# A change to a kernel

A Trainium2 kernel in Tile. Each change is traced through the code before it is run; then its result is given, and at the end why.

## The inputs

From the reference program:

~~~python
kernel_name = 'mk_perceiver_d4_seqx_r4_4fa2cb'
~~~

The reference program's inputs, by name, type and shape:

~~~text
x: float32 [2, 256, 256]
ctx_1024: float32 [2, 4096, 256]
mask_BxS2_ik0: int32 [2, 4096]
L0_xattn_q_w: float32 [256, 256]
L0_xattn_q_b: float32 [256]
L0_xattn_k_w: float32 [256, 256]
L0_xattn_k_b: float32 [256]
L0_xattn_v_w: float32 [256, 256]
L0_xattn_v_b: float32 [256]
L0_attn_w_down_q: float32 [128, 256]
L0_attn_w_down_kv: float32 [128, 256]
L0_attn_w_up_q: float32 [1024, 128]
L0_attn_w_up_k: float32 [1024, 128]
L0_attn_w_up_v: float32 [1024, 128]
L0_attn_w_out: float32 [256, 1024]
L0_attn_ln_scale: float32 [256]
L0_attn_ln_bias: float32 [256]
L0_ffn_w1: float32 [1024, 256]
L0_ffn_conv_w: float32 [1024, 1, 3]
L0_ffn_conv_b: float32 [1024]
L0_ffn_w2: float32 [256, 1024]
L1_xattn_Wq: float32 [256, 256]
L1_xattn_Wk: float32 [256, 256]
L1_xattn_Wv: float32 [256, 256]
L1_xattn_Wo: float32 [256, 256]
L1_attn_Wq: float32 [256, 256]
L1_attn_Wk: float32 [256, 256]
L1_attn_Wv: float32 [256, 256]
L1_attn_Wu: float32 [256, 256]
L1_attn_bu: float32 [256]
L1_ffn_gate_w: float32 [256, 16]
L1_ffn_gate_b: float32 [16]
L1_ffn_shared_wg: float32 [256, 128]
L1_ffn_shared_wu: float32 [256, 128]
L1_ffn_shared_wd: float32 [128, 256]
L1_ffn_experts_wg: float32 [16, 256, 128]
L1_ffn_experts_wu: float32 [16, 256, 128]
L1_ffn_experts_wd: float32 [16, 128, 256]
L2_attn_norm_w: float32 [256]
L2_attn_Wq: float32 [256, 1024]
L2_attn_Wkv: float32 [256, 2048]
L2_attn_Wout: float32 [1024, 256]
L2_attn_Wg: float32 [256, 16]
L2_ffn_W_r: float32 [256, 256]
L2_ffn_W_k: float32 [256, 256]
L2_ffn_W_v: float32 [256, 256]
L2_ffn_mu_r: float32 [256]
L2_ffn_mu_k: float32 [256]
L3_xattn_Wq: float32 [256, 256]
L3_xattn_Wk: float32 [256, 256]
L3_xattn_Wv: float32 [256, 256]
L3_xattn_Wp: float32 [256, 256]
L3_xattn_focusing_factor: float32 []
L3_attn_Wqkv: float32 [256, 768]
L3_attn_bqkv: float32 [768]
L3_attn_Wout: float32 [256, 256]
L3_attn_bout: float32 [256]
L3_ffn_wqkv: float32 [2, 256, 1536]
L3_ffn_q_scale: float32 [2, 64]
L3_ffn_k_scale: float32 [2, 64]
L3_ffn_wo: float32 [2, 512, 256]
L3_ffn_ln_g: float32 [2, 256]
L3_ffn_ln_b: float32 [2, 256]
L3_ffn_w1: float32 [2, 256, 1364]
L3_ffn_b1: float32 [2, 1364]
L3_ffn_w2: float32 [2, 682, 256]
L3_ffn_b2: float32 [2, 256]
~~~

## The kernel

This version passes the check below. Parts that the changes do not touch are left out, as marked.

~~~python
# ... lines 1 to 3 stand in the diff
import concourse.tile as tile
from concourse import mybir
from concourse.masks import make_identity
F32 = mybir.dt.float32
BF16 = mybir.dt.bfloat16
I32 = mybir.dt.int32
AF = mybir.ActivationFunctionType
ALU = mybir.AluOpType
AX = mybir.AxisListType
P = 128
NB = 2
S = 256
T = NB * S
NT = T // P
D = 256
ND = D // P
NK = 4096
KC = 512
NKC = NK // KC
H = 16
DH = D // H
HP = 32
NC16 = H * HP // P
NHALF = NC16 // 2
VH = DH + 1
VW = (H - 1) * VH + HP
NG = P // HP
HID = 682
NHC = -(-HID // P)
NEG = -1e30
# ... lines 34 to 46 left out
        for n, shape in (("b1", (2, 6)), ("b2", (2,)), ("lg", (2,)), ("lb", (2,)), ("scales", (4,)))
# ... lines 48 to 51 left out
class Net:
    def __init__(self, tc, ctx, ins, out):
        self.tc, self.nc, self.ins, self.out = tc, tc.nc, ins, out
        self.psum, self.temp, self.bufs = None, None, {}
# ... lines 56 to 59 left out
        self.small = pool("small", bufs=6)
        self.constants()
    @contextmanager
    def banks(self, mm=2, sc=2, acc=2):
        assert mm + 2 * sc + acc <= 8
        with self.tc.tile_pool(name="psum", space=bass.MemoryType.PSUM, reuse_waits="tile") as pool:
            before = self.psum, self.bufs
            self.psum, self.bufs = pool, dict(mm=mm, sc=sc, acc=acc)
            yield
            self.psum, self.bufs = before
    @contextmanager
    def stage(self):
        with self.banks(), self.tc.tile_pool(name="temp", bufs=2, reuse_waits="tile") as self.temp:
            yield
    def bank(self, tag, name):
        shape = [P, 2, 512] if tag == "sc" else [P, 512]
        return self.psum.tile(shape, F32, tag=tag, name=name, bufs=self.bufs[tag])
    def mm(self, name="mm"):
        return self.bank("mm", name)
    def sc(self, name="sc"):
        return self.bank("sc", name)
    def acc(self, name="acc"):
# ... lines 82 to 89 stand in the diff
    def load(self, *names):
        nc = self.nc
        t = self.weights.tile([P, 2048], F32, tag="w", name=f"w_{names[0]}")
        at, parts = 0, []
        for name in names:
            src = self.ins[name]
            n = int(np.prod(src.shape[1:]))
            letters = "abcde"[: len(src.shape) - 1]
            flat = src
            view = t[:, at : at + n]
            if len(letters) > 1:
                flat = src.rearrange(f"p {' '.join(letters)} -> p ({' '.join(letters)})")
                sizes = {c: s for c, s in zip(letters, src.shape[1:])}
                view = view.rearrange(f"p ({' '.join(letters)}) -> p {' '.join(letters)}", **sizes)
            nc.sync.dma_start(out=t[:, at : at + n], in_=flat)
            parts.append(view)
            at += n
        assert at <= 2048, (names, at)
        return parts[0] if len(parts) == 1 else parts
    def vec(self, name, pool=None):
        if pool is None:
# ... lines 111 to 121 left out
        t = pool.tile(list(src.shape), F32, name=f"c_{name}", tag=f"c_{name}")
        self.nc.sync.dma_start(out=t, in_=src)
        return t
    def constants(self):
        nc, const = self.nc, self.const
        c = lambda shape, name, dtype=F32: const.tile(shape, dtype, name=name, tag=name)
        self.x = self.new_x()
        nc.sync.dma_start(out=self.x, in_=self.ins["xT"])
        self.vectors = c([P, sum(int(np.prod(v)) for v in VECTORS.values())], "vectors")
        self.ident = c([P, P], "ident")
        make_identity(nc, self.ident)
        self.ident16 = c([P, P], "ident16", BF16)
        nc.vector.tensor_copy(self.ident16, self.ident)
        self.ones = c([P, P], "ones")
        nc.gpsimd.memset(self.ones, 1.0)
        self.share = c([P, P], "share")
        nc.gpsimd.memset(self.share, 1.0 / D)
        self.eps5 = c([P, 1], "eps5")
        nc.gpsimd.memset(self.eps5, 1e-5)
# ... lines 141 to 146 stand in the diff
        part = self.small.tile(shape, BF16, tag=f"part{x.shape[1:]}", name="part", bufs=2)
        rest = self.small.tile(shape, F32, tag=f"rest{x.shape[1:]}", name="rest", bufs=2)
        for i in range(2):
            of = rest if i else x
            nc.vector.tensor_copy(part, of)
            nc.vector.tensor_copy(outs[:, i, ..., :n], part)
            nc.vector.tensor_tensor(rest, of, part, ALU.subtract)
        nc.vector.tensor_copy(outs[:, 2, ..., :n], rest)
    def inverses(self, a, ps=None):
        ps = self.mm("sums") if ps is None else ps
        for qt in range(2):
            self.matmuls(ps[:, qt * NG : (qt + 1) * NG], [(a[:, qt * P : (qt + 1) * P], self.den)])
        r = self.small.tile([P, 2, NG], F32, tag="inverses", name="inverses", bufs=2)
        self.nc.vector.reciprocal(r, ps[:, : 2 * NG].rearrange("p (q g) -> p q g", g=NG))
        return r
    def to_heads(self, r, ps=None):
        ps = self.mm("den") if ps is None else ps
        for qt in range(2):
            for g in range(NG):
                self.nc.tensor.matmul(
                    ps[g * HP : (g + 1) * HP, qt * P : (qt + 1) * P],
# ... lines 168 to 173 left out
    def copy(self, out, in_):
        self.nc.any.tensor_copy(out, in_)
# ... lines 176 to 208 left out
        ps = self.acc("rstd_ps")
# ... lines 210 to 238 left out
    def project(self, w, chunks, m):
        ps = self.mm("proj")
        self.matmuls(ps, [(w[:, d, m * P : (m + 1) * P], c) for d, c in enumerate(chunks)])
        return ps
    def add_projection(self, x, w, chunks, bias=None, more=(), pool=None):
# ... lines 244 to 256 left out
    def self_attention(self, work, qT, kT, v_of, oT, mask=None, causal=False, gates=None, before=None, negated=None):
        nc = self.nc
        HR = P // 2
        items = [(c, b, qt) for c in range(qT.shape[1]) for b in range(NB) for qt in range(2)]
        state, pTs, os = {}, {}, {}
        def scores(n):
            c, b, qt = items[n]
            nk = (qt + 1) * P if causal else S
            q0 = b * S + qt * P
            sc = self.sc("scores")
            for j in range(2):
                rows = slice(j * HR, (j + 1) * HR)
                nc.tensor.matmul(
                    sc[:, j, :nk],
                    lhsT=qT[rows, c, q0 : q0 + P],
                    rhs=kT[rows, c, b * S : b * S + nk],
                    start=True,
                    stop=True,
                )
            top = self.sm(2, name="top")
            p = work.tile([P, 2, S], F32, tag="p", name="p", bufs=5)
            if mask is None:
                nc.vector.tensor_reduce(top, sc[:, :, :nk], AX.X, ALU.max, negate=True)
            else:
                for j in range(2):
                    nc.vector.tensor_tensor_reduce(
                        p[:, j, :nk],
                        sc[:, j, :nk],
                        mask[:, qt, :nk],
                        -1.0 if negated is None else negated(b * 2 + qt, c * 2 + j),
                        -NEG,
                        ALU.add,
                        ALU.min,
                        top[:, j : j + 1],
                    )
            r = self.sm(2, name="r")
            for j in range(2):
                nc.scalar.activation(
                    p[:, j, :nk],
                    sc[:, j, :nk] if mask is None else p[:, j, :nk],
                    AF.Exp,
                    bias=top[:, j : j + 1],
                    scale=1.0 if mask is None else -1.0,
                    accum_out=r[:, j : j + 1],
                )
            state[n] = p, r
# ... lines 303 to 311 left out
        def transpose(n):
            c, b, qt = items[n]
            p, _ = state.pop(n)
# ... lines 315 to 326 left out
        def weigh(n):
            c, b, _ = items[n]
            o, pT = self.acc("o"), pTs.pop((c, b))
            for j in range(2):
                for kt in range(2):
                    q0 = kt * P if causal else 0
                    nc.tensor.matmul(
                        o[j * HR : (j + 1) * HR, q0:S],
                        lhsT=v_of(b * 2 + kt, c * 2 + j),
                        rhs=pT[:, j, kt, q0:],
                        start=kt == 0,
                        stop=kt == 1,
                    )
            nc.vector.tensor_copy(oT[:, c, b * S : (b + 1) * S], o[:, :S])
# ... lines 341 to 355 left out
    def context_attention(self, x, q_bias, k_bias, v_bias, wq, wk, values, layer, alive=None, block=None):
        tc = self.tc
        by_program = {mybir.EngineType.PE, mybir.EngineType.DVE, mybir.EngineType.Activation}
        with tc.tile_pool(name="xa", bufs=1, reuse_waits="tile") as big, tc.tile_pool(name="xa_ctx", bufs=2, reuse_waits="tile") as cpool:
            a = ContextAttention(self, layer, big, cpool, (wk, k_bias), v_bias)
            if layer == 0:
                self.nc.sync.dma_start(out=self.vectors, in_=self.ins["vectors"])
                self.context_constants()
                self.focus = Focus(self)
            a.wv, wo = values()
            if block is not None:
                with tc.manual_schedule(engines={mybir.EngineType.PE}), self.stage():
                    x = block(x, a.begin(3))
            with tc.manual_schedule(engines=by_program):
                return self.attend_to_context(a, x, q_bias, wq, wo, alive)
    def attend_to_context(self, a, x, q_bias, wq, wo, alive):
        tc = self.tc
        with self.stage():
            norm = self.center(self.halves(x))
            if not a.begun:
                a.beginning = a.begin(2)
# ... lines 377 to 383 stand in the diff
        ):
            a.attend(vpool, ppool, fpool)
        with self.stage():
            return a.give_back(x, wo)
    def context_constants(self):
        nc, const = self.nc, self.const
        c = lambda shape, name, dtype=F32: const.tile(shape, dtype, name=name, tag=name)
        NR = NB * NKC
        self.den = c([P, NG], "den")
        nc.vector.tensor_copy(self.den, self.ident.rearrange("p (g r) -> p g r", r=HP)[:, :, DH])
        self.key_masks = self.tc.dram_tile([2, NR, KC], F32, name="key_masks")
        with self.tc.tile_pool(name="mask", bufs=1, reuse_waits="tile") as tmp:
            mi = tmp.tile([NR, KC], I32, name="mask_i", tag="mask_i")
            nc.sync.dma_start(out=mi, in_=self.ins["mask"])
            mf = tmp.tile([NR, KC], F32, name="mask_f", tag="mask_f")
            nc.vector.tensor_copy(mf, mi)
            masks = tmp.tile([NR, 2, KC], F32, name="masks", tag="masks")
# ... lines 401 to 405 left out
    def find_alive(self):
# ... lines 407 to 409 left out
        for b in range(NB):
            for sign, base in ((1, -b * NKC), (-1, b * NKC + NKC - 1)):
                nc.gpsimd.affine_select(
# ... lines 413 to 416 left out
                    fill=0.0,
# ... lines 418 to 421 left out
        ps = self.mm("alive_ps")
# ... lines 423 to 438 left out
        nc.vector.tensor_reduce(scale, src, AX.X, ALU.max, apply_absolute_value=True)
# ... lines 440 to 449 left out
    def quantize_weights(self, work, w, total, n, engine):
        nc = self.nc
        ps = self.mm("w_mean")
# ... lines 453 to 457 left out
        for at in range(0, 2048, 1024):
            part = w[:, at : at + 1024]
# ... lines 460 to 481 left out
def run(steps, n=None):
    for _ in steps if n is None else zip(range(n), steps):
        pass
class Focus:
    def __init__(self, net):
        self.net, self.nc = net, net.nc
        const, nc = net.const, net.nc
        src = net.ins["L3x_wk"]
        self.wk = const.tile(list(src.shape), F32, name="f_wk", tag="f_wk")
# ... lines 491 to 498 left out
        self.kc = [const.tile([P, ND, D + 1], F32, name=f"kc{b}", tag=f"kc{b}") for b in range(NB)]
    def magnitudes(self, pool, y, total, t, ps, scales=(1.0, -0.01)):
# ... lines 501 to 505 left out
    def weigh(self, y, total, factor):
        nc = self.nc
        top, norm = (self.net.sm(NT, name=n, tag=n) for n in ("f_top", "f_norm"))
        nc.scalar.activation(y, y, AF.Ln, bias=self.eps)
        ready = self.net.sm(1, name="ready", tag="ready")
        nc.scalar.activation(ready, self.eps, AF.Exp)
        nc.gpsimd.tensor_scalar(y, y, self.power[:, 0:1], 1.0, ALU.mult, ALU.mult)
        yield
        nc.vector.tensor_reduce(top, y, AX.X, ALU.max, negate=True)
        yield
        for t in range(NT):
            nc.scalar.activation(
                y[:, t, :], y[:, t, :], AF.Exp, bias=top[:, t : t + 1], accum_out=norm[:, t : t + 1]
            )
            if t % 2:
                yield
        nc.vector.tensor_tensor(factor, total[:, 0, :], total[:, 1, :], ALU.add)
        nc.vector.tensor_scalar(factor, factor, 1.0 / D, 1e-6, ALU.mult, ALU.add)
        nc.vector.reciprocal(norm, norm)
        nc.vector.tensor_tensor(factor, factor, norm, ALU.mult)
# ... lines 526 to 553 left out
        nc, net = self.nc, self.net
# ... lines 555 to 577 left out
    def start(self, b, pool):
        self.b, self.pool, self.chunks, self.ctx, self.weighing, self.taken = b, pool, [], [], [], []
        self.loads = iter([(kc, i) for kc in range(NKC) for i in range(2)])
        self.tokens = pool.tile([P, NT, D + 1], F32, name="f_tok", tag="f_tok", bufs=1)
# ... lines 582 to 584 left out
    def load(self):
        KH = KC // 2
        kc, i = next(self.loads, (None, None))
        if kc is None:
            return
        ctx = self.pool.tile([P, ND, KH], F32, name="f_ctx", tag="f_ctx", bufs=2)
        self.nc.sync.dma_start(out=ctx, in_=self.net.ins["ctxT"][self.b, kc, :, :, i * KH : (i + 1) * KH])
        self.ctx.append(ctx)
    def load_tokens(self):
        kc = next(self.token_loads, None)
        if kc is not None:
            src = self.net.ins["ctx"][self.b, kc * KC : (kc + 1) * KC].rearrange("(t p) d -> p t d", p=P)
            self.nc.sync.dma_start(out=self.tokens[:, :, :D], in_=src)
    def project(self, kc, first, n=1):
        net, nc = self.net, self.nc
        if first == 0:
            y = self.pool.tile([P, NT, D], F32, name="fy", tag="fy", bufs=3)
            total = net.sm(2, NT, name="f_total", tag="f_total")
            factor = net.sm(NT, name="f_factor", tag="f_factor")
            self.chunks.append((y, total, factor))
            self.weighing.append(self.weigh(y, total, factor))
            if kc == 0:
                self.load_tokens()
        ps = net.mm("f_ps")
        y, total, factor = self.chunks[kc]
        for i in range(n):
            t = first + i
            if t % 2 == 0:
# ... lines 613 to 638 stand in the diff
    PER = 16
    LAG = 2
    KEY_TILES = 14
    VALUE_TILES = 11
    def __init__(self, net, layer, big, cpool, keys, v_bias):
        self.net, self.nc, self.layer, self.cpool = net, net.nc, layer, cpool
        (self.wk, self.k_bias), self.v_bias = keys, v_bias
        tile = lambda shape, name: big.tile(shape, F32, name=f"xa_{name}", tag=name)
        self.queries = tile([P, NB, NC16, S], "q")
# ... lines 648 to 652 left out
        self.key_tiles = [tile([P, KC], f"k{i}") for i in range(self.KEY_TILES)]
# ... lines 654 to 656 left out
        self.mx, self.weights, self.values, self.value_ctx, self.key_ctx = {}, {}, {}, {}, []
        self.key_loads = iter([(b, kc) for b, _ in self.UNITS for kc in range(0, NKC, 2)])
        self.value_loads = iter([(b, kc, k2) for b in range(NB) for kc in range(NKC) for k2 in range(2)])
        self.load_keys_ctx()
    def fill_key_tiles(self, first, last):
        for t in self.key_tiles[first:last]:
            self.nc.scalar.copy(t, self.net.ones[:, 0:1].to_broadcast([P, KC]))
    def begin(self, n):
        self.begun = n
        if self.layer > 0:
# ... lines 667 to 673 stand in the diff
        by_batch = lambda ap: ap.rearrange("p (b s) -> p b s", b=NB)
        self.q_bias, self.alive = q_bias, alive
        pair = net.sc("q_ps")
        chunks = net.mm("q_ps"), net.mm("q_ps"), pair[:, 0], pair[:, 1]
        def project(c, copied=True):
            net.matmuls(chunks[c], [(wq[:, d, c * P : (c + 1) * P], of) for d, of in enumerate(norm.chunks)])
            if copied:
                nc.scalar.copy(self.queries[:, :, c], by_batch(chunks[c]))
        project(0, copied=False)
        net.measure(norm)
        project(1)
        project(2)
        ps = net.widen(norm.rstd)
        nc.scalar.copy(self.wide, ps)
        project(3)
        nc.vector.tensor_tensor(self.q[0], chunks[0][:, :S], self.wide[:, :S], ALU.mult)
        self.add_bias(nc.vector, 0, 0)
        nc.scalar.copy(self.queries[:, 1, 0], chunks[0][:, S:])
    def add_bias(self, engine, b, c):
        of, bias = self.queries[:, b, c], self.q_bias[:, c : c + 1]
        if self.alive is None:
            engine.tensor_scalar(of, of, bias, 1.0, ALU.add, ALU.mult)
        else:
            engine.tensor_scalar(of, of, bias, self.alive[:, b : b + 1], ALU.add, ALU.mult)
# ... lines 698 to 702 left out
    def give_back(self, x, wo):
        new = self.net.new_x()
        for m in range(ND):
            ps = self.net.mm("proj")
            for b in range(NB):
                self.net.matmuls(
                    ps[:, b * S : (b + 1) * S],
                    [(wo[:, c, m * P : (m + 1) * P], self.q[b * NC16 + c]) for c in range(NC16)],
                )
# ... lines 712 to 757 stand in the diff
                self.weighings.setdefault(g + behind, []).append(kc)
            logs.add(g + 1)
# ... lines 760 to 808 stand in the diff
                at += 1
# ... lines 810 to 816 stand in the diff
        focus = net.focus
        self.vpool, self.ppool = vpool, ppool
        for _ in range(4):
            self.load_values_ctx()
        focus.start(self.layer, fpool)
        fills = self.plan()
        n = len(self.UNITS)
        ready = net.sm(1, name="ready", tag="ready")
        nc.scalar.activation(ready, net.eps5, AF.Exp)
# ... lines 826 to 854 stand in the diff
        b, kc = next(self.key_loads, (None, None))
        if b is None:
            return
        pair = []
        for i in range(2):
            ctx = self.cpool.tile([P, ND, KC], F32, name=f"ctx_k{i}", tag=f"ctx_k{i}", bufs=1)
# ... lines 861 to 888 stand in the diff
            mask = net.key_masks[self.layer, b * NKC + kc + i]
            nc.sync.dma_start(out=rows[:, DH + 1], in_=mask.unsqueeze(0).to_broadcast([NG, KC]))
            for g in range(NG):
                at = i * HR + g * DH
                nc.sync.dma_start(out=k[g * HP : g * HP + DH, :], in_=dense[at : at + DH, :])
    def load_values_ctx(self):
        b, kc, k2 = next(self.value_loads, (None, None, None))
        if b is None:
            return
        KH = KC // 2
# ... lines 899 to 926 stand in the diff
        nc.vector.tensor_tensor(out, self.weighed, self.net.to_heads(self.inverses), ALU.mult)
# ... lines 928 to 934 stand in the diff
        if n == 0:
            self.mx[u] = self.net.small.tile([P, 2, NG, NKC], F32, tag="mx", name="mx", bufs=2)
        k, mx = self.key_tiles[(u * NKC + kc) % self.KEY_TILES], self.mx[u]
        banks, parts = self.net.four("s1")
        for i in range(NG):
            rows = slice(i * HP, (i + 1) * HP)
            nc.tensor.matmul(
                banks[i],
                lhsT=self.q[u][rows, qt * P : (qt + 1) * P],
                rhs=k[rows, :],
# ... lines 945 to 952 stand in the diff
                nc.vector.tensor_reduce(top, mx[:, qt], AX.X, ALU.max, negate=True)
    def scores(self, u, n):
        nc = self.nc
        kc, k2 = n // 2, n % 2
        k = self.key_tiles[(u * NKC + kc) % self.KEY_TILES]
        banks, parts = self.net.four("s2")
        for kk in range(2):
            at = slice((2 * k2 + kk) * P, (2 * k2 + kk + 1) * P)
            for i in range(NG):
                rows = slice(i * HP, (i + 1) * HP)
                nc.tensor.matmul(
                    banks[i][:, kk * S : (kk + 1) * S],
                    lhsT=k[rows, at],
                    rhs=self.q[u][rows, :],
                    start=True,
                    stop=True,
                )
        self.weights[u, n] = p = self.ppool.tile([P, NG, 2 * S], F32, name="p", tag="p", bufs=2)
        for i, sc in parts:
            nc.scalar.activation(p[:, i : i + sc.shape[1], :], sc, AF.Exp, scale=DH**-0.5)
    def weigh(self, u, n):
# ... lines 974 to 995 stand in the diff
    return net.context_attention(x, qb, kb, vb, wq, wk, lambda: net.load("L0x_wv", "L0x_wo"), 0)
def l0_attn(net, x):
    nc, tc = net.nc, net.tc
    wdq, wdkv, wuv = net.load("L0a_wdq", "L0a_wdkv", "L0a_wuv")
    wuq, wuqs = net.load("L0a_wuq", "L0a_wuqs")
    wuk, wuks = net.load("L0a_wuk", "L0a_wuks")
    wout = net.load("L0a_wout")
    g, be = net.vec("L0a_g"), net.vec("L0a_b")
    norm = net.center(net.halves(x), gamma=g)
    net.measure(norm, again=net.eps5)
    NCH = 8
    with tc.tile_pool(name="l0a", bufs=1, reuse_waits="tile") as big, tc.tile_pool(name="l0a_w", bufs=2, reuse_waits="tile") as work:
        cos, sin = net.vec("rope_cos", big), net.vec("rope_sin", big)
        lat, downs = [], (wdq, wdkv)
        bias = net.acc("beta_ps")
        for i, w in enumerate(downs):
            net.matmuls(bias[:, i : i + 1], [(w[:, d, :], be[:, d : d + 1]) for d in range(ND)])
        beta = big.tile([P, 2], F32, name="beta", tag="beta")
        nc.vector.tensor_copy(beta, bias[:, :2])
        made = [net.project(w, norm.chunks, 0) for w in downs]
        wide = net.widened(norm.rstd)
        for i, ps in enumerate(made):
# ... lines 1018 to 1045 left out
        net.quantized = [net.load("L0f_w1"), net.load("L0f_w2")]
        totals = []
        def add_up(c):
            if c >= NCH - 2:
                totals.append(big.tile([P, 1], F32, name=f"w_abs{c}", tag=f"w_abs{c}"))
                w = net.quantized[c - NCH + 2].rearrange("p a b -> p (a b)")
                nc.vector.tensor_reduce(totals[-1], w, AX.X, ALU.add, apply_absolute_value=True)
# ... lines 1053 to 1062 left out
def l0_ffn(net, x, between):
# ... lines 1064 to 1067 left out
    with tc.tile_pool(name="l0f", bufs=1, reuse_waits="tile") as big, tc.tile_pool(name="l0f_w", bufs=2, reuse_waits="tile") as work:
# ... lines 1069 to 1119 left out
def l0_ffn_and_l1_xattn(net, x):
    wq, wk = net.load("L1x_wq", "L1x_wk")
    wv, wo = net.load("L1x_wv", "L1x_wo")
# ... lines 1123 to 1126 left out
def small_attention(net, x, wq, wk, wv, wo, scale, qb=None, kb=None, vb=None, ob=None, window=None):
    by_program = {mybir.EngineType.PE, mybir.EngineType.DVE, mybir.EngineType.Activation}
    with net.tc.manual_schedule(engines=by_program):
        with net.tc.tile_pool(name="sa", bufs=1, reuse_waits="tile") as big, net.tc.tile_pool(name="sa_w", bufs=1, reuse_waits="tile") as work:
            a = SmallAttention(net, big, work, scale, vb, window)
            with net.banks(mm=1, sc=3, acc=1), net.tc.tile_pool(name="temp", bufs=2, reuse_waits="tile") as net.temp:
# ... lines 1133 to 1135 left out
class SmallAttention:
    UNITS = [(b, c) for b in range(NB) for c in range(NC16)]
    def __init__(self, net, big, work, scale, v_bias, window):
        self.net, self.nc, self.work, self.scale, self.v_bias = net, net.nc, work, scale, v_bias
# ... lines 1140 to 1150 left out
        self.weights, self.weighed = {}, {}
    def project(self, norm, wq, wk, wv, q_bias, k_bias):
        net, nc, hc = self.net, self.nc, norm.chunks
# ... lines 1154 to 1162 left out
        heads = self.v[:, :, : H * VH].rearrange("p t (h e) -> p t h e", e=VH)[:, :, :, :DH]
        def values(t2):
# ... lines 1165 to 1169 left out
            for t in range(2):
# ... lines 1171 to 1173 left out
                else:
                    bias = self.v_bias.rearrange("p (h e) -> p h e", e=DH)
# ... lines 1176 to 1212 left out
    def both(self, name, rows_of, columns_of):
        nc = self.nc
        pairs = [self.net.sc(name) for _ in range(2)]
# ... lines 1216 to 1234 left out
    def keys(self, u):
        b, c = self.UNITS[u]
        return self.k[:, c, b * S : (b + 1) * S]
    def first_scores(self, u):
        tops = self.tops[u % 2].rearrange("p q (h e) -> p h q e", e=HP)
        for i, sc in enumerate(self.both("s1", self.q[u], self.keys(u))):
            self.nc.vector.tensor_reduce(
                tops[:, 2 * i : 2 * i + 2, :, DH],
                sc.rearrange("p h (q k) -> p h q k", q=2),
                AX.X,
                ALU.max,
                negate=True,
            )
    def shift_queries(self, u, ps):
        for qt in range(2):
            self.nc.tensor.transpose(ps[:, qt * P : (qt + 1) * P], self.tops[u % 2][:, qt, :], self.net.ident)
        self.nc.vector.tensor_tensor(self.q[u], self.q[u], ps[:, :S], ALU.add)
    def scores(self, u):
        self.weights[u] = []
        for sc in self.both("s2", self.keys(u), self.q[u]):
            p = self.work.tile([P, 2, 2 * S], F32, name="p", tag="p", bufs=6)
            self.nc.scalar.activation(p, sc, AF.Exp, scale=self.scale)
            self.weights[u].append(p)
    def weigh(self, u):
        nc = self.nc
        b, c = self.UNITS[u]
        self.acc = acc = self.net.acc("attn_acc")
        ps = self.weights.pop(u)
        for kt in range(2):
            for i in range(NG):
                at = (c * NG + i) * VH
                nc.tensor.matmul(
                    acc[i * HP : (i + 1) * HP, :S],
                    lhsT=self.v[:, b * 2 + kt, at : at + HP],
                    rhs=ps[i // 2][:, i % 2, kt * S : (kt + 1) * S],
                    start=kt == 0,
                    stop=kt == 1,
                )
        self.weighed[u] = self.work.tile([P, S], F32, name="a", tag="a", bufs=3)
        nc.scalar.copy(self.weighed[u], acc[:, :S])
    def normalize(self, u, ps):
        nc, a = self.nc, self.weighed.pop(u)
        b, c = self.UNITS[u]
        den = self.net.to_heads(self.inverses, ps)
        nc.vector.tensor_tensor(self.oT[:, c, b * S : (b + 1) * S], a, den, ALU.mult)
def l1_attn(net, x):
    wq, wk = net.load("L1a_wq", "L1a_wk")
    wv, wo = net.load("L1a_wv", "L1a_wo")
    ob, kb = net.vec("L1a_ob"), net.vec("row16")
    return small_attention(net, x, wq, wk, wv, wo, 1.0 / 16.0, kb=kb, ob=ob)
def l1_ffn(net, x):
# ... lines 1286 to 1291 left out
    with (
        tc.manual_schedule(engines={mybir.EngineType.PE, mybir.EngineType.DVE}),
        tc.tile_pool(name="l1f", bufs=1, reuse_waits="tile") as big,
        tc.tile_pool(name="l1f_w", bufs=2, reuse_waits="tile") as work,
    ):
# ... lines 1297 to 1299 left out
        parts = big.tile([P, NT, R3], F32, name="parts", tag="parts")
# ... lines 1301 to 1308 left out
        ps = net.mm("gate_ps")
# ... lines 1310 to 1325 left out
        sc = next(shared)
# ... lines 1327 to 1333 left out
        first = work.tile([P, T], F32, tag="shared", name="shared", bufs=1)
# ... lines 1335 to 1337 left out
        weights, made, taken = {}, {}, {-1: first}
        def start(e):
            if e >= E:
                return
            if e % 2 == 0:
                pair = net.load(*(f"L1f_e{w}{e + i}" for i in range(2) for w in "gud"))
                weights[e], weights[e + 1] = pair[:3], pair[3:]
            *_, made[e] = hidden(weights[e][:2], hc)
        def take(e):
# ... lines 1347 to 1349 left out
            taken[e] = work.tile([P, T], F32, tag="a", name="a", bufs=6)
# ... lines 1351 to 1388 left out
        ps = net.mm("wT_ps")
# ... lines 1390 to 1413 left out
def l2_xattn(net, x):
    nc, tc = net.nc, net.tc
    KT = NK // P
    new = net.new_x()
    with (
        tc.manual_schedule(engines={mybir.EngineType.PE}),
        tc.tile_pool(name="l2x", bufs=1, reuse_waits="tile") as big,
        tc.tile_pool(name="l2x_t", bufs=5, reuse_waits="tile") as cpool,
        tc.tile_pool(name="l2x_n", bufs=4, reuse_waits="tile") as npool,
    ):
# ... lines 1424 to 1427 left out
        def weights(b):
            p = big.tile([P, 2, NK], F32, name=f"p{b}", tag=f"p{b}")
            mx = net.sm(2, NKC, name="mx")
# ... lines 1431 to 1453 left out
            N = 1024
            sums = net.sm(2, NK // N, name="sums")
# ... lines 1456 to 1483 left out
        pairs = [(b, k) for b in range(NB) for k in range(0, KT, 2)]
# ... lines 1485 to 1515 left out
def l2_attn(net, x):
    nc, tc, const = net.nc, net.tc, net.const
    wq, wk = net.load("L2a_wq"), net.load("L2a_wk")
    wv, wout = net.load("L2a_wv"), net.load("L2a_wout")
# ... lines 1520 to 1524 left out
    net.measure(norm, again=eps)
    hc = norm.chunks
    NCH = 8
    with tc.tile_pool(name="l2a", bufs=1, reuse_waits="tile") as big, tc.tile_pool(name="l2a_w", bufs=2, reuse_waits="tile") as work:
# ... lines 1529 to 1538 left out
        ps = net.mm("gate_ps")
# ... lines 1540 to 1570 left out
def l2_ffn(net, x):
    nc, tc = net.nc, net.tc
    wr, wk, wv = net.load("L2f_wr", "L2f_wk", "L2f_wv")
# ... lines 1574 to 1580 left out
    with tc.tile_pool(name="l2f", bufs=1, reuse_waits="tile") as big:
# ... lines 1582 to 1585 left out
                t = big.tile([P, T], F32, name="part", tag="part", bufs=2)
# ... lines 1587 to 1604 left out
def l3_xattn(net, x):
    nc, tc, focus = net.nc, net.tc, net.focus
    wq, wv, wp = net.load("L3x_wq", "L3x_wv", "L3x_wp")
    norm = net.center(net.halves(x))
    net.measure(norm)
    with tc.tile_pool(name="l3x", bufs=1, reuse_waits="tile") as big, tc.tile_pool(name="l3x_w", bufs=2, reuse_waits="tile") as work:
# ... lines 1611 to 1621 left out
        weigh = {}
# ... lines 1623 to 1667 left out
    full = pool.tile([P, 2, S], F32, name=f"{name}_f", tag=f"{name}_f")
    nc.gpsimd.memset(full, 0.0)
    for qt in range(2):
# ... lines 1671 to 1687 left out
    wq, wk = net.load("L3a_wq", "L3a_wk")
    wv, wo = net.load("L3a_wv", "L3a_wo")
# ... lines 1690 to 1693 left out
def l3_ffn(net, x):
# ... lines 1695 to 1697 left out
    with tc.tile_pool(name="l3f", bufs=1, reuse_waits="tile") as big, tc.tile_pool(name="l3f_w", bufs=2, reuse_waits="tile") as work:
# ... lines 1699 to 1761 left out
            bias = big.tile([P, 2, 2], F32, name="bias", tag="bias")
# ... lines 1763 to 1858 left out
        net = Net(tc, ctx, ins, out)
# ... lines 1860 to 1913 left out
    ctx = i["ctx_1024"]
# ... lines 1915 to 1960 left out
    wq, wk, wv = np.split(i["L3_attn_Wqkv"], 3, -1)
# ... lines 1962 to 1999 left out
~~~

## The check

Each version is built for the chip and then run in the instruction-level simulator with its race detector on. The run must end, and the outputs must be finite and agree with the reference within bounds. A version can fail by a data race, a semaphore race, a deadlock, NaN or inf, wrong values, a read of memory that it has not written, or a refusal by the build. The simulator fills memory that was never written with NaN and refuses most reads of bytes that still belong to an earlier tile. Tile gives a tile its slot at its first write; tiles of one tag take their slots in the order in which the code first writes them, while other ready work may be reordered; a deadlock over slots is found when the kernel is built.

## Change 1, to the kernel above

~~~diff
--- before.py
+++ after.py
@@ -1,3 +1,4 @@
+from functools import partial
 from contextlib import ExitStack, contextmanager, nullcontext
 import numpy as np
 import concourse.bass as bass
@@ -82,8 +83,7 @@
         return self.bank("acc", name)
     def four(self, name):
         ones, pair = [self.mm(name) for _ in range(2)], self.sc(name)
-        banks = [*ones, pair[:, 0], pair[:, 1]]
-        return banks, [(0, ones[0].unsqueeze(1)), (1, ones[1].unsqueeze(1)), (2, pair)]
+        return [*ones, pair[:, 0], pair[:, 1]], [(0, ones[0].unsqueeze(1)), (1, ones[1].unsqueeze(1)), (2, pair)]
     def sm(self, *shape, dtype=F32, tag=None, name="sm"):
         n = int(np.prod(shape))
         return self.small.tile([P, *shape], dtype, tag=tag or f"sm{n}", name=name)
@@ -141,6 +141,11 @@
     def matmuls(self, out, pairs):
         for i, (lhsT, rhs) in enumerate(pairs):
             self.nc.tensor.matmul(out, lhsT=lhsT, rhs=rhs, start=i == 0, stop=i == len(pairs) - 1)
+    def by_columns(self, out, pairs):
+        for i, (lhsT, rhs) in enumerate(pairs):
+            for g in range(NG):
+                cols = slice(g * HP, (g + 1) * HP)
+                self.nc.tensor.matmul(out[cols], lhsT=lhsT[:, cols], rhs=rhs, start=i == 0, stop=i == len(pairs) - 1)
     def in_three(self, outs, x, n):
         nc = self.nc
         shape = list(x.shape)
@@ -377,7 +382,7 @@
                 run(a.beginning, 1)
             a.take_queries(norm, wq, q_bias, alive)
         with (
-            self.banks(mm=3, sc=2, acc=1),
+            self.banks(mm=4, sc=2, acc=0),
             tc.tile_pool(name="xa_v", bufs=1, reuse_waits="tile") as vpool,
             tc.tile_pool(name="xa_p", bufs=1, reuse_waits="tile") as ppool,
             tc.tile_pool(name="focus", bufs=2, reuse_waits="tile") as fpool,
@@ -613,26 +618,25 @@
                 self.load()
             ctx = self.ctx[kc * 2 + t // 2]
             at = slice(t % 2 * P, (t % 2 + 1) * P)
-            net.matmuls(ps[:, i * D : (i + 1) * D], [(ctx[:, d, at], self.wk[:, d, :]) for d in range(ND)])
+            net.by_columns(ps[:, i * D : (i + 1) * D], [(ctx[:, d, at], self.wk[:, d, :]) for d in range(ND)])
         nc.scalar.copy(y[:, first : first + n, :], ps[:, : n * D].rearrange("p (t d) -> p t d", t=n))
         self.taken += [(y, total, first + i) for i in range(n)]
-        yield
     def magnitudes_of_taken(self):
         for y, total, t in self.taken:
             self.magnitudes(self.pool, y, total, t, y[:, t, :])
         self.taken = []
-    def add_up(self, kc, m):
+    def add_up(self, kc, m, first, n=1):
         nc = self.nc
         k, _, _ = self.chunks[kc]
-        ps = self.net.mm("kc_sum")[:, : D + 1]
-        self.net.matmuls(ps, [(k[:, t, m * P : (m + 1) * P], self.tokens[:, t, :]) for t in range(NT)])
-        yield
-        kc_sum = self.kc[self.b][:, m, :]
+        cols = slice(first * P, (first + n) * P + first + n - 1)
+        ps = self.net.mm("kc_sum")[:, : cols.stop - cols.start]
+        self.net.by_columns(ps, [(k[:, t, m * P : (m + 1) * P], self.tokens[:, t, cols]) for t in range(NT)])
+        kc_sum = self.kc[self.b][:, m, cols]
         if kc == 0:
             nc.vector.tensor_copy(kc_sum, ps)
         else:
             nc.vector.tensor_tensor(kc_sum, kc_sum, ps, ALU.add)
-        if m == ND - 1:
+        if m == ND - 1 and first + n == 2:
             self.load_tokens()
 class ContextAttention:
     UNITS = [(b, c) for b in range(NB) for c in range(NC16)]
@@ -667,7 +671,7 @@
             self.fill_key_tiles(0, self.KEY_TILES)
             yield
         for j in range(n):
-            run(self.project_keys(j))
+            self.project_keys(j, 0, 2)
             yield
     def take_queries(self, norm, wq, q_bias, alive):
         net, nc = self.net, self.nc
@@ -712,46 +716,54 @@
             self.nc.vector.tensor_tensor(new[:, m, :], x[:, m, :], ps, ALU.add)
         return new
     def plan(self):
+        for ease in range(40):
+            fills = self.plan_with(0.05 * ease)
+            if fills is not None:
+                return fills
+    def plan_with(self, ease):
         PER, LAG, n = self.PER, self.LAG, len(self.UNITS)
         STEPS = (n + 1) * PER + LAG + 2
         focus = self.net.focus
-        fills, todo, kinds, last = {}, [], {}, n * PER
+        fills, todo, last = {}, [], n * PER
         self.done = {}
-        short, full = 2.0, 2.75
         taken = [0.0] * (STEPS + 8)
+        small = [0.0] * (STEPS + 8)
         for u in range(n):
             at = PER * (u + 1)
-            fills[at] = self.shift_queries(u)
+            fills[at] = [partial(self.shift_queries, u)]
             taken[at - 1] += 0.3
             taken[at] += 0.43
+            small[at] = 0.5
             at = PER * (u + 2) + LAG + 1
             self.done[at] = u
-            taken[at - 1] += 0.43
             taken[at] += 0.25
+            small[at] = 0.8
             if u < n - 1:
-                fills[at + 1] = self.normalize(u)
+                fills[at + 1] = [partial(self.normalize, u)]
                 taken[at + 1] += 0.43 if self.v_bias is None else 0.8
+                small[at + 1] = 0.7
+        make = dict(keys=self.project_keys, values=self.project_values, features=focus.project, sums=focus.add_up)
+        add = lambda deadline, earliest, kind, *which: todo.append([deadline, earliest, kind, which, 0])
         for kc in range(NKC):
             first = 5 + 31 * kc // 2
-            todo += [(first + 2 * t + 4, first + t, ("features", kc, t)) for t in range(NT)]
-            todo += [(first + 29.5 + m, first + 14, ("sums", kc, m)) for m in range(ND)]
+            for t in range(0, NT, 2):
+                add(first + 2 * t + 6, first + t, "features", kc, t)
+            for m in range(ND):
+                add(first + 29.5 + m, first + 14, "sums", kc, m)
         for j in range(self.begun, n * NKC // 2):
             i = 2 * j + 1 - self.KEY_TILES
-            free = max(4 * j - 8, 2 * i + PER + LAG + 1 if i >= 0 else 0)
-            todo.append((4 * j - (5 if j < NKC // 2 else 3), free + 1, ("keys", j)))
+            free = max(4 * j - 9, 2 * i + PER + LAG + 1 if i >= 0 else 0)
+            add(4 * j - (5 if j < NKC // 2 else 4), free + 1, "keys", j)
         for b in range(NB):
             for kc in range(NKC):
                 for k2 in range(2):
                     i = b * NKC + kc - self.VALUE_TILES
                     free = (i // NKC + 1) * NC16 * PER + LAG + 2 * (i % NKC) + 2 if i >= 0 else -1
-                    first = (b * NC16 + 1) * PER + LAG + 2 * kc + k2
-                    todo.append((first, free + 1, ("values", b, kc, k2)))
-        todo.sort()
-        fixed = sorted(fills)
-        make = dict(keys=self.project_keys, values=self.project_values, features=focus.project, sums=focus.add_up)
+                    add((b * NC16 + 1) * PER + LAG + 2 * kc + k2 - 1, free + 1, "values", b, kc, k2)
+        todo.sort(key=lambda t: t[:2])
         self.weighings, self.rankings, costs = {}, {}, focus.costs()
-        begin, over, logs, credit = {}, {}, set(), 0.0
-        ranked, at, waiting = 0, 0, []
+        begin, over, logs, credit, due = {}, {}, set(), 0.0, 0.0
+        ranked, at, waiting, keyed = 0, 0, [], -9
         def take_logs(g):
             kc, _ = waiting.pop(0)
             for behind in (0, 2, 3, 4, 5):
@@ -760,49 +772,58 @@
             taken[g + 2] += 1.22
             taken[g + 5] += 0.65
             begin[kc] = g + 6
-        def ready(g, deadline, earliest, which):
-            kind, kc, *_ = which
-            if earliest > g or (g in logs and kind != "sums" and deadline > g):
+        def ready(g, deadline, earliest, kind, which, part):
+            if earliest > g or (g in logs and kind != "sums" and deadline > g + 1):
                 return False
             if kind == "keys":
-                return kinds.get(g - 1) != kind or deadline <= g
+                return part > 0 or keyed < g - 2 or deadline <= g + 1
+            kc = which[0]
             if kind == "features":
-                return kc < 3 or not any(w[:2] == ("sums", kc - 3) for _, _, w in todo)
+                return kc < 3 or not any(w[2] == "sums" and w[3][0] == kc - 3 for w in todo)
             return kind != "sums" or over.get(kc, g) + 1 < g
-        def pressed(g):
-            for n, (deadline, _, _) in enumerate(todo):
-                if n + 1 + sum(g < f <= deadline for f in fixed) > deadline - g:
-                    return True
-            return False
+        def rate(g):
+            most, parts = 0.0, 0
+            for deadline, _, _, _, part in todo:
+                parts += 2 - part
+                room = int(deadline) - g + 1 - sum(small[g : int(deadline) + 1])
+                most = max(most, parts / max(room, 0.5))
+            return most
         for g in range(STEPS):
-            room = short
-            t = None if g in fills else next((t for t in todo if ready(g, *t)), None)
-            if t is not None:
-                todo.remove(t)
-                kind, *which = t[2]
-                kinds[g] = kind
-                assert t[0] >= g or kind in ("features", "sums"), (g, t)
-                fills[g] = make[kind](*which)
+            due = min(due + rate(g), 3.0) if g >= PER else 2.0
+            k = int(due + 0.5 - small[g])
+            due -= small[g]
+            done = 0
+            k = max(k, sum(2 - t[4] for t in todo if t[0] < g + 1 and ready(g, *t)))
+            while done < k:
+                t = next((t for t in todo if ready(g, *t)), None)
+                if t is None:
+                    break
+                deadline, _, kind, which, part = t
+                assert deadline + 0.5 >= g or kind in ("features", "sums"), (g, t)
+                parts = min(2 - part, k - done)
                 if kind == "features":
-                    kc, tile = which
-                    if tile + 1 < NT and pressed(g):
-                        todo.remove(next(t for t in todo if t[2] == ("features", kc, tile + 1)))
-                        fills[g] = focus.project(kc, tile, 2)
-                        room, tile = full, tile + 1
-                    if tile == NT - 1:
-                        waiting.append((kc, g))
+                    which, part0 = (which[0], which[1] + part), ()
                 else:
-                    room = full
-                    taken[g] += 0.42 * (kind == "sums")
-                    if kind == "sums" and waiting and waiting[0][1] < g - 1:
-                        take_logs(g - 1)
+                    part0 = (part,)
+                fills.setdefault(g, []).append(partial(make[kind], *which, *part0, parts))
+                done += parts
+                t[4] += parts
+                if t[4] == 2:
+                    todo.remove(t)
+                if kind == "keys":
+                    keyed = g
+                if kind == "sums":
+                    taken[g] += 0.13 + 0.14 * parts
+                if kind == "features" and t[4] == 2 and t[3][1] == 2:
+                    waiting.append((t[3][0], g))
+            due -= done
             if g < PER:
-                room = 0.5
-            if g >= last + 1:
-                room = 2.2
+                room, due = 0.5, 0.0
+            else:
+                room = 1.3 if g < last else 1.6
             if waiting and waiting[0][1] < g and (ranked == waiting[0][0] or ranked + 1 == waiting[0][0] and at >= 30):
                 take_logs(g)
-            credit = min(credit, 0.5) + room - taken[g]
+            credit = min(credit, 0.5) + room + ease - taken[g]
             while ranked < NKC and begin.get(ranked, STEPS) <= g and credit > 0.3:
                 self.rankings.setdefault(g, []).append(ranked)
                 credit -= costs[at]
@@ -810,7 +831,8 @@
                 if at == len(costs):
                     over[ranked] = g
                     ranked, at = ranked + 1, 0
-        assert not todo and ranked == NKC, (todo, ranked)
+        if todo or ranked < NKC:
+            return None
         return fills
     def attend(self, vpool, ppool, fpool):
         net, nc, PER, LAG = self.net, self.nc, self.PER, self.LAG
@@ -826,29 +848,32 @@
         rankings = {}
         for g in range((n + 1) * PER + LAG + 2):
             second = g - PER - LAG
+            if 0 <= second < n * PER:
+                self.scores(second // PER, second % PER)
             if g < n * PER:
-                self.first_scores(g // PER, g % PER)
+                pair = self.first_scores(g // PER, g % PER)
             run(self.beginning)
             if 1 <= g < n:
                 self.finish_queries(g)
             if self.layer == 0:
                 for t in self.key_tiles[4:][3 * g : 3 * g + 3]:
                     nc.gpsimd.memset(t, 1.0)
-            run(fills.get(g, ()))
+            if 0 <= second - 1 < n * PER:
+                self.weigh((second - 1) // PER, (second - 1) % PER)
+            if g < n * PER:
+                self.finish_first_scores(g // PER, g % PER, pair)
+            for fill in fills.get(g, ()):
+                fill()
             for kc in self.rankings.get(g, ()):
                 if kc not in rankings:
                     y, _, factor = focus.chunks[kc]
                     rankings[kc] = focus.sparsify(fpool, y, factor)
                 run(rankings[kc], 1)
-            if 0 <= second < n * PER:
-                self.scores(second // PER, second % PER)
             focus.magnitudes_of_taken()
-            if 0 <= second - 1 < n * PER:
-                self.weigh((second - 1) // PER, (second - 1) % PER)
             if g in self.done:
                 self.inverses = net.inverses(self.weighed)
                 if self.done[g] == n - 1:
-                    run(self.normalize(n - 1))
+                    self.normalize(n - 1)
             for kc in self.weighings.get(g, ()):
                 run(focus.weighing[kc], 1)
     def load_keys_ctx(self):
@@ -861,28 +886,32 @@
             self.nc.sync.dma_start(out=ctx, in_=self.net.ins["ctxT"][b, kc + i])
             pair.append(ctx)
         self.key_ctx.append(pair)
-    def project_keys(self, j):
+    def project_keys(self, j, first, n=1):
         net, nc = self.net, self.nc
         (b, c), kc = self.UNITS[j // (NKC // 2)], j % (NKC // 2) * 2
         HR = P // 2
-        dense = self.cpool.tile([P, KC], F32, name="k_dense", tag="k_dense")
-        ps = net.mm("k_ps")
+        if first == 0:
+            self.dense = self.cpool.tile([P, KC], F32, name="k_dense", tag="k_dense")
+        dense, at = self.dense, slice(first * S, (first + n) * S)
+        ps = net.mm("k_ps")[:, : n * S]
         for d in range(ND):
             for i, ctx in enumerate(self.key_ctx[j]):
-                nc.tensor.matmul(
-                    ps[i * HR : (i + 1) * HR, :],
-                    lhsT=self.wk[:, d, c * HR : (c + 1) * HR],
-                    rhs=ctx[:, d, :],
-                    start=d == 0,
-                    stop=d == ND - 1,
-                )
-            if d < ND - 1:
-                yield
+                for row in (i * HR, i * HR + HP):
+                    col = c * HR + row % HR
+                    nc.tensor.matmul(
+                        ps[row : row + HP, :],
+                        lhsT=self.wk[:, d, col : col + HP],
+                        rhs=ctx[:, d, at],
+                        start=d == 0,
+                        stop=d == ND - 1,
+                    )
+        if self.k_bias is None:
+            nc.scalar.copy(dense[:, at], ps)
+        else:
+            nc.scalar.activation(dense[:, at], ps, AF.Identity, bias=self.k_bias[:, c : c + 1])
+        if first + n < 2:
+            return
         self.load_keys_ctx()
-        if self.k_bias is None:
-            nc.scalar.copy(dense, ps)
-        else:
-            nc.scalar.activation(dense, ps, AF.Identity, bias=self.k_bias[:, c : c + 1])
         for i in range(2):
             k = self.key_tiles[(2 * j + i) % self.KEY_TILES]
             rows = k.rearrange("(g r) n -> g r n", r=HP)
@@ -899,28 +928,27 @@
         ctx = self.cpool.tile([P, ND, KH], F32, name="ctx_v", tag="ctx_v", bufs=4)
         self.nc.sync.dma_start(out=ctx, in_=self.net.ins["ctxT"][b, kc, :, :, k2 * KH : (k2 + 1) * KH])
         self.value_ctx[b, kc, k2] = ctx
-    def project_values(self, b, kc, k2):
+    def project_values(self, b, kc, k2, first, n=1):
         net, nc = self.net, self.nc
-        if k2 == 0:
+        if k2 == first == 0:
             v = self.vpool.tile([P, KC // P, VW], F32, name="xv", tag="xv", bufs=self.VALUE_TILES)
             nc.gpsimd.memset(v, 1.0)
             self.values[b, kc] = v
         v, ctx = self.values[b, kc], self.value_ctx[b, kc, k2]
         ps = net.mm("v_ps")
-        for kk in range(2):
-            at = slice(kk * P, (kk + 1) * P)
-            net.matmuls(ps[:, kk * D : (kk + 1) * D], [(ctx[:, d, at], self.wv[:, d, :]) for d in range(ND)])
-            if kk == 0:
-                yield
-        heads = v[:, 2 * k2 : 2 * k2 + 2, : H * VH].rearrange("p k (h e) -> p k h e", e=VH)
-        nc.scalar.copy(heads[:, :, :, :DH], ps.rearrange("p (k h e) -> p k h e", k=2, e=DH))
-        self.load_values_ctx()
+        for i in range(n):
+            at = slice((first + i) * P, (first + i + 1) * P)
+            net.by_columns(ps[:, i * D : (i + 1) * D], [(ctx[:, d, at], self.wv[:, d, :]) for d in range(ND)])
+        at = 2 * k2 + first
+        heads = v[:, at : at + n, : H * VH].rearrange("p k (h e) -> p k h e", e=VH)
+        nc.scalar.copy(heads[:, :, :, :DH], ps[:, : n * D].rearrange("p (k h e) -> p k h e", k=n, e=DH))
+        if first + n == 2:
+            self.load_values_ctx()
     def shift_queries(self, u):
         nc = self.nc
         ps = self.net.mm("top_ps")
         for qt in range(2):
             nc.tensor.transpose(ps[:, qt * P : (qt + 1) * P], self.tops[qt], self.net.ident)
-        yield
         nc.vector.tensor_tensor(self.q[u], self.q[u], ps[:, :S], ALU.add)
     def normalize(self, u):
         nc, out = self.nc, self.q[u]
@@ -928,7 +956,6 @@
         if self.v_bias is not None:
             c = self.UNITS[u][1]
             nc.vector.tensor_scalar_add(out, out, self.v_bias[:, c : c + 1])
-        yield
     def first_scores(self, u, n):
         nc = self.nc
         kc, qt = n // 2, n % 2
@@ -945,8 +972,12 @@
                 start=True,
                 stop=True,
             )
-        for i, sc in parts:
-            nc.vector.tensor_reduce(mx[:, qt, i : i + sc.shape[1], kc], sc, AX.X, ALU.max)
+        for i, sc in parts[:2]:
+            nc.vector.tensor_reduce(mx[:, qt, i : i + 1, kc], sc, AX.X, ALU.max)
+        return parts[2][1]
+    def finish_first_scores(self, u, n, pair):
+        nc, mx = self.nc, self.mx[u]
+        nc.vector.tensor_reduce(mx[:, n % 2, 2:, n // 2], pair, AX.X, ALU.max)
         if n == self.PER - 1:
             for qt in range(2):
                 top = self.tops[qt].rearrange("p (h e) -> p h e", e=HP)[:, :, DH]
@@ -974,22 +1005,23 @@
         nc = self.nc
         kc, k2 = n // 2, n % 2
         b, c = self.UNITS[u]
-        if n == 0:
-            self.acc = self.net.acc("attn_acc")
+        acc = self.net.mm("attn_acc")[:, :S]
         ps, v = self.weights.pop((u, n)), self.values[b, kc]
         for kk in range(2):
             for i in range(NG):
                 at = (c * NG + i) * VH
                 nc.tensor.matmul(
-                    self.acc[i * HP : (i + 1) * HP, :S],
+                    acc[i * HP : (i + 1) * HP],
                     lhsT=v[:, 2 * k2 + kk, at : at + HP],
                     rhs=ps[:, i, kk * S : (kk + 1) * S],
-                    start=n == kk == 0,
-                    stop=n == self.PER - 1 and kk == 1,
+                    start=kk == 0,
+                    stop=kk == 1,
                 )
-        if n == self.PER - 1:
-            self.weighed = self.ppool.tile([P, S], F32, name="a", tag="a")
-            nc.vector.tensor_copy(self.weighed, self.acc[:, :S])
+        if n == 0:
+            self.weighed = self.ppool.tile([P, S], F32, name="a", tag="a", bufs=2)
+            nc.vector.tensor_copy(self.weighed, acc)
+        else:
+            nc.vector.tensor_tensor(self.weighed, self.weighed, acc, ALU.add)
 def l0_xattn(net, x):
     wk, wq = net.load("L0x_wk", "L0x_wq")
     qb, kb, vb = net.vec("L0x_qb"), net.vec("L0x_kb"), net.vec("L0x_vb")
~~~

### Trace

1. The hunks in order.
 - `partial` is imported, and `four` is written in one return.
 - `by_columns` is new: matmuls in 32-column groups, each writing one PSUM quadrant.
 - Banks in `attend` go from mm=3, sc=2, acc=1 to mm=4, sc=2, acc=0.
 - `Focus.project` and `add_up` lose their yields, and `add_up` gains a column range over `tokens`.
 - `begin` calls `project_keys(j, 0, 2)` directly.
 - `plan` becomes a search over `plan_with`; its fills are lists of partials with half-size parts.
 - `attend` reorders: scores, first_scores, weigh, finish_first_scores, fills, rankings, done.
 - `project_keys` and `project_values` work in halves.
 - `shift_queries` and `normalize` become plain calls.
 - `first_scores` leaves its pair to `finish_first_scores`.
 - `weigh` uses an mm bank per step and sums in SBUF in `self.weighed`, tag "a", now bufs=2.

2. Banks: `assert mm + 2 * sc + acc <= 8` gives 4+4+0 = 8. Does anything in `attend` still ask for acc? The old user, `self.net.acc("attn_acc")`, is now `self.net.mm("attn_acc")`. `rstd_ps` belongs to `widen`, which the printed code calls in the earlier stage. No printed acc use remains inside `attend`.

3. `by_columns`: for each pair, four matmuls write `out[cols]`, rows 0-31, 32-63, 64-95 and 96-127, with `start=i == 0`. The Trainium skill's PSUM page says a first matmul clears bits over the bank times only the quadrants it writes. Group g=1 starting therefore does not disturb g=0. For i=1 of `project`, columns 256-511 start after columns 0-255 have finished both d steps, so the cleared bits no longer matter. This closes.

4. `add_up` columns: first=0, n=1 gives 0 to 128. First=1, n=1 gives 128 to 2*128+1 = 257. First=0, n=2 gives 0 to 257. Tokens are D+1 = 257 wide. In `add_up`, `load_tokens` fires only on m=1 with first+n=2, and m=0 sorts earlier, so the old tokens have all been read in program order, which Tile tracks.

5. `project_keys`: rows for i=0 are 0 and 32, for i=1 64 and 96; col is `c * HR + row % HR`, so 0 or 32 past c*64. That matches the old 64-wide split. With first=0, n=1, dense columns 0-255 are written; with first=1, columns 256-511. The DMAs out come only after `first + n < 2` fails. Could j+1 take `self.dense` between the halves of j? `todo` is sorted by deadline and a started j is ready with `part > 0`, so j comes first. Closed.

6. `project_values`: `k2 == first == 0` allocates and memsets v once per kc. `at = 2*k2 + first` covers 0 to 3 over four halves. Each half fills its own token tile of heads, and the next context load follows the second half. Closed.

7. `first_scores`: the pair at i=2 is reduced into `mx[:, n % 2, 2:, n // 2]`, shape [P, 2] from [P, 2, 512]. With two sc slots, step g holds scores' pair and first_scores' pair. Both are released by readers in the same step, before the next `scores`. The mm order in a step begins with two for scores, two for first_scores, then one for weigh. The fifth waits until one of these four banks is free, and their readers, Exp and the reduces in `first_scores`, depend on nothing later. Weight tiles "p" have two slots: step g writes p(n) while weigh(n-1) is pending, and p(n-2) was consumed in the previous step. No cycle appears.

8. `weigh`: start is kk=0 and stop kk=1, in one bank, four quadrants. At n=0 the code does `self.weighed = self.ppool.tile(... bufs=2)` and copies; later n adds. Over n=0..15 the sum is complete. When is it read, and under which name? `self.inverses = net.inverses(self.weighed)` runs if `g in self.done`, and `normalize` reads `self.weighed` again.

9. Numbers, PER=16, LAG=2. second = g-18, and weigh runs on second-1 = g-19. Unit 0, n=15: g=34. `self.done[at] = u` has `at = PER * (u + 2) + LAG + 1`, 35 for u=0. At g=35, g-19 = 16, so `self.weigh(1, 0)` runs, and in the new loop it stands above `if g in self.done`. It rebinds `self.weighed` to unit 1's fresh tile holding only unit 1's first product. The inverses for unit 0 are then taken from that tile.

10. The next step, g=36: `fills[at + 1] = [partial(self.normalize, u)]` runs after `weigh(1, 1)`. So `out = self.q[0]` receives unit 1's sum over two of its 16 steps, multiplied by inverses of unit 1's first step alone. Does the printed code keep unit 0's tile elsewhere? `normalize` takes only `self.weighed`, and `inverses` the same; nothing else names it. Before the change the rebinding stood under `n == self.PER - 1`, so at g=35 and 36 the name still meant unit 0. The second "a" slot keeps the bytes apart, but the name has moved on.

11. Middle and last: u=3 gives done at 83, where weigh(4, 0) runs, so the same. With n = 2*4 = 8 units, the last is u=7: done at 147, g-19 = 128 is not below 128, so no rebinding occurs and unit 7 alone is right. Seven of eight units carry another unit's partial sum. Denominator and sum are both positive and written, so the values stay finite. No read is unordered, because Tile follows the tiles actually named.

12. The planner: `plan_with` may return None for every ease, which would break `fills.get`. `costs` and much of `focus` are left out, so this cannot be settled from the printed lines.

13. Forecast: the certain fault is the accumulator name moved one step before its readers, on every schedule, in the context attention's outputs for seven units. It gives finite but badly wrong attention results that reach the output through `give_back`. A planner failure at build is only possible.

Verdict before the run: it gives wrong values (chance of passing: 4 in 100).

### Result

The version produced NaN or inf.

~~~text
NonfiniteError: inverses_11418 has 4096 nonfinite elements, 100%
~~~

## Trying a fix

Step 9 found the rebinding. `inverses_11418` comes from `net.inverses(self.weighed)`, reading another unit's first product. That product covers 256 keys; likely all are masked there, so `reciprocal` gets zeros, hence "100%". The tile holds 1024 values. Each unit needs its own name.

~~~diff
--- before.py
+++ after.py
@@ -660,4 +660,5 @@
         self.begun, self.beginning = 0, iter(())
         self.mx, self.weights, self.values, self.value_ctx, self.key_ctx = {}, {}, {}, {}, []
+        self.weighed = {}
         self.key_loads = iter([(b, kc) for b, _ in self.UNITS for kc in range(0, NKC, 2)])
         self.value_loads = iter([(b, kc, k2) for b in range(NB) for kc in range(NKC) for k2 in range(2)])
@@ -872,5 +873,5 @@
             focus.magnitudes_of_taken()
             if g in self.done:
-                self.inverses = net.inverses(self.weighed)
+                self.inverses = net.inverses(self.weighed[self.done[g]])
                 if self.done[g] == n - 1:
                     self.normalize(n - 1)
@@ -953,5 +954,5 @@
     def normalize(self, u):
         nc, out = self.nc, self.q[u]
-        nc.vector.tensor_tensor(out, self.weighed, self.net.to_heads(self.inverses), ALU.mult)
+        nc.vector.tensor_tensor(out, self.weighed.pop(u), self.net.to_heads(self.inverses), ALU.mult)
         if self.v_bias is not None:
             c = self.UNITS[u][1]
@@ -1019,8 +1020,8 @@
                 )
         if n == 0:
-            self.weighed = self.ppool.tile([P, S], F32, name="a", tag="a", bufs=2)
-            nc.vector.tensor_copy(self.weighed, acc)
+            self.weighed[u] = self.ppool.tile([P, S], F32, name="a", tag="a", bufs=2)
+            nc.vector.tensor_copy(self.weighed[u], acc)
         else:
-            nc.vector.tensor_tensor(self.weighed, self.weighed, acc, ALU.add)
+            nc.vector.tensor_tensor(self.weighed[u], self.weighed[u], acc, ALU.add)
 def l0_xattn(net, x):
     wk, wq = net.load("L0x_wk", "L0x_wq")
~~~

Unit 0's inverses at g=35 and its `normalize` at g=36 now read the tile completed at g=34. Unit 2 takes that slot only at g=51, so two slots suffice and no tile or bank is added. The last unit is popped in its own done step. The remaining risk is that the nonfinite sums had another source in left-out lines, or that a later fault was hidden. Chance of passing: 84 in 100.

The patched version passed the check.

The run confirms that sums kept per unit let the version pass; it was not run on a chip. The patch cures the fault and gives up nothing: the early weighing, the per-step "mm" bank and both "a" slots stay. Masking as the source of the zeros was a guess at left-out lines, and the pass does not prove it. No other printed place needs mending: `SmallAttention` already keeps `self.weighed[u]`.

## Why change 1 failed

The rule comes from the code: a reader uses the tile that its name denotes when its line is traced. Tile orders accesses to that tile and cannot know that another was meant. Before the change, `self.weighed` was bound only under `n == self.PER - 1`, so both delayed readers came before the next binding. A chip would run the same misdirected reads, so it is harmed too.

A full softmax sum contains the largest exponential; a partial one, shifted by the maximum over all keys, need not. If its keys are masked or far below that maximum, every `AF.Exp` can give 0 and `nc.vector.reciprocal` then gives inf. This remains the likely path, since no message shows the denominator.

The trace in hindsight. Steps 8 to 11 reached the misplaced name, and their step numbers hold on recount. The outcome failed in step 11: "Denominator and sum are both positive and written, so the values stay finite." That was assumed; an exponential is only non-negative once it underflows. Step 13 repeats the error with "It gives finite but badly wrong attention results", and the verdict of wrong values rests on it.

The printed `mask = net.key_masks[...]` row, with the reciprocal in `inverses` unguarded, suggested that a sum over 256 keys can be exactly zero, although the lines that build the masks are left out. Step 11's unit 3 widens this: unit 4 belongs to the other batch, with another mask row, so the first 256 keys of either batch can do it.

Step 12's suspicion is answered by the runs: the failing version was built and got as far as computing inverses, and the patched version passes with the planner unchanged.

To carry over. When an accumulator's first write moves to the start of a unit, check which tile the name denotes at each delayed reader; and before calling a wrong denominator finite, check whether a partial softmax sum shifted by the full maximum can be zero.
